# A change to a kernel

A Trainium2 kernel in Tile for eight cores. Each change is traced through the code before it is run; then its result is given, and at the end why.

## The inputs

From the reference program:

~~~python
kernel_name = 'mk_prb_d2_jaxref_r8_40acb0'
~~~

The reference program's inputs, by name, type and shape, before any split over the cores:

~~~text
L0_attn_x: bfloat16 [4, 512, 128]
L0_attn_W_disp: bfloat16 [128, 256]
L0_attn_W_val: bfloat16 [128, 128]
L0_attn_rel_pos_emb: bfloat16 [64, 16]
L0_attn_W_strain: bfloat16 [16, 16]
L0_attn_W_pos: bfloat16 [16, 16]
L0_attn_W_bond: bfloat16 [16, 1]
L0_attn_W_dmg: bfloat16 [16, 16]
L0_attn_b_dmg: bfloat16 [16]
L0_attn_W_dmg_out: bfloat16 [16, 1]
L0_attn_b_dmg_out: bfloat16 [1]
L0_attn_W_cproj: bfloat16 [128, 128]
L0_ffn_scale: bfloat16 [128]
L0_ffn_gate_w: bfloat16 [16, 128]
L0_ffn_gate_b: bfloat16 [16]
L0_ffn_mlp1_w: bfloat16 [16, 256, 128]
L0_ffn_mlp1_b: bfloat16 [16, 256]
L0_ffn_mlp2_w: bfloat16 [16, 128, 128]
L0_ffn_mlp2_b: bfloat16 [16, 128]
L1_attn_w_qkv: bfloat16 [128, 384]
L1_attn_w_out: bfloat16 [128, 128]
L1_ffn_rw1: bfloat16 [128, 512]
L1_ffn_rb1: bfloat16 [512]
L1_ffn_rw2: bfloat16 [512, 8]
L1_ffn_rb2: bfloat16 [8]
L1_ffn_W1: bfloat16 [8, 128, 512]
L1_ffn_b1: bfloat16 [8, 512]
L1_ffn_W2: bfloat16 [8, 512, 128]
L1_ffn_b2: bfloat16 [8, 128]
~~~

## The kernel

This version passes the check below. Parts that the changes do not touch are left out, as marked.

~~~python
from concourse import mybir
import concourse.bass as bass
from concourse.libnrt import PhysicalAddress, get_dma_mask_from_physical, logical_to_physical_core_id
AF = mybir.ActivationFunctionType
ALU = mybir.AluOpType
AX = mybir.AxisListType
ET = mybir.EngineType
BF = mybir.dt.bfloat16
F32 = mybir.dt.float32
I32 = mybir.dt.int32
PSUM = bass.MemoryType.PSUM
T = 512
W = 64
NH = 8
NEG = -1.0e30
# ... lines 16 to 22 stand in the diff
    return {
        "L0_attn_x": (batch, None, None),
        "L0_attn_W_disp": (None, "hbm"),
        "L0_attn_W_val": (None, "hbm"),
        "L0_attn_W_cproj": ("hbm", None),
        "L0_ffn_mlp1_w": ("hbm", None, None),
        "L0_ffn_mlp1_b": ("hbm", None),
        "L0_ffn_mlp2_w": ("hbm", None, None),
        "L0_ffn_mlp2_b": ("hbm", None),
    }
def kernel(tc, ins, outs):
    nc = tc.nc
    with (
# ... lines 36 to 46 stand in the diff
    base = arm.logical - arm.logical % 8
    return PhysicalAddress.from_phys(logical_to_physical_core_id(base + rank, arm.node_id_4), node_id=arm.node_id_4)
def _send(cc, dst, src, sem, arm, rank):
    pa = _peer(arm, rank)
    mask = get_dma_mask_from_physical(arm.pa.phys, pa.phys)
    cc.remote_dma(dst, src, remote_sem=sem, pid=pa.pnc, routing_id=pa.rid, dma_engine_mask=mask)
    return bin(mask).count("1")
def _body(tc, nc, I, out, sb, ps, recv, gath, cc):
    half_v = nc.vector.partition_id() % 2
    half_s = nc.sync.partition_id() % 2
    valD = nc.dram_tensor("valD", [(W - 1) + T, VE], BF)
    rD = nc.dram_tensor("rD", [8, T], BF)
    x1D = nc.dram_tensor("x1D", [T, 128], F32)
    def t_(shape, dt, name, **kw):
        return sb.tile(shape, dt, name=name, **kw)
    def pm(dt=F32, n=512):
        return ps.tile([128, n], dt, name="pm", tag="pm", bufs=2)
    q0, q1 = nc.sync, nc.scalar
    x_sb = t_([128, 4, 128], BF, "x_sb")
    q0.dma_start(out=x_sb[:], in_=I("L0_attn_x")[0].rearrange("(k p) c -> p k c", p=128))
# ... lines 67 to 69 left out
    q1.dma_start(out=wstr[:], in_=I("L0_attn_W_strain")[:, :].unsqueeze(0).to_broadcast([8, 16, 16]))
    wdmg = t_([128, 16], BF, "wdmg")
    q1.dma_start(out=wdmg[:], in_=I("L0_attn_W_dmg")[:, :].unsqueeze(0).to_broadcast([8, 16, 16]))
    vecs = t_([128, 3], BF, "vecs")
    q0.dma_start(out=vecs[:, 0:1], in_=I("L0_attn_W_bond")[:, :].unsqueeze(0).to_broadcast([8, 16, 1]))
    q0.dma_start(out=vecs[:, 1:2], in_=I("L0_attn_W_dmg_out")[:, :].unsqueeze(0).to_broadcast([8, 16, 1]))
    q0.dma_start(out=vecs[:, 2:3], in_=I("L0_attn_b_dmg")[:].unsqueeze(0).unsqueeze(2).to_broadcast([8, 16, 1]))
    wpos = t_([16, 8, 16], BF, "wpos")
    q0.dma_start(out=wpos[:], in_=I("L0_attn_W_pos")[:, :].unsqueeze(1).to_broadcast([16, 8, 16]))
    rel = t_([64, 16], BF, "rel")
    q0.dma_start(out=rel[:], in_=I("L0_attn_rel_pos_emb")[:, :])
    wval = t_([128, 64], BF, "wval")
    q0.dma_start(out=wval[:], in_=I("L0_attn_W_val")[:, :])
    bdo = t_([128, 1], BF, "bdo")
    q0.dma_start(out=bdo[:], in_=I("L0_attn_b_dmg_out")[:].unsqueeze(0).to_broadcast([128, 1]))
    gw = t_([16, 128], BF, "gw")
    q0.dma_start(out=gw[:], in_=I("L0_ffn_gate_w")[:, :])
    gb = t_([128, 16], BF, "gb")
    q0.dma_start(out=gb[:], in_=I("L0_ffn_gate_b")[:].unsqueeze(0).to_broadcast([128, 16]))
    fsc = t_([128, 1], BF, "fsc")
    q0.dma_start(out=fsc[:], in_=I("L0_ffn_scale")[:].unsqueeze(1))
    m1 = t_([128, 1024], BF, "m1")[:].rearrange("p (a b) -> p a b", a=8)
    q0.dma_start(out=m1, in_=I("L0_ffn_mlp1_w")[:, :, :].rearrange("e (i two) c -> i e two c", two=2)[:, :, 0, :])
    b1r = t_([8, 256], BF, "b1r")
    q0.dma_start(out=b1r[:], in_=I("L0_ffn_mlp1_b")[:, :])
    m2 = t_([128, 1024], BF, "m2")[:].rearrange("p (a b) -> p a b", a=8)
    q0.dma_start(out=m2, in_=I("L0_ffn_mlp2_w")[:, :, :].rearrange("e o i -> o e i"))
    b2r = t_([8, 128], BF, "b2r")
    q0.dma_start(out=b2r[:], in_=I("L0_ffn_mlp2_b")[:, :])
    wcp = t_([64, 128], BF, "wcp")
    q0.dma_start(out=wcp[:], in_=I("L0_attn_W_cproj")[:, :])
    wqkv = t_([128, 384], BF, "wqkv")
    q0.dma_start(out=wqkv[:], in_=I("L1_attn_w_qkv")[:, :])
    wout = t_([128, 128], BF, "wout")
    q0.dma_start(out=wout[:], in_=I("L1_attn_w_out")[:, :])
    rw1 = t_([128, 512], BF, "rw1")
    q0.dma_start(out=rw1[:], in_=I("L1_ffn_rw1")[:, :])
    rw2 = t_([128, 4, 8], BF, "rw2")
    q0.dma_start(out=rw2[:], in_=I("L1_ffn_rw2")[:, :].rearrange("(k p) e -> p k e", p=128))
    bias1 = t_([36, 128], BF, "bias1")
    q0.dma_start(out=bias1[0:32, :], in_=I("L1_ffn_b1")[:, :].rearrange("e (k f) -> (e k) f", f=128))
    q0.dma_start(out=bias1[32:36, :], in_=I("L1_ffn_rb1")[:].rearrange("(k f) -> k f", f=128))
    rb2 = t_([1, 8], BF, "rb2")
    q0.dma_start(out=rb2[:], in_=I("L1_ffn_rb2")[:].unsqueeze(0))
    fb2 = t_([8, 128], BF, "fb2")
    q0.dma_start(out=fb2[:], in_=I("L1_ffn_b2")[:, :])
    ident = t_([128, 128], BF, "ident")
    mask8 = t_([128, 8], BF, "mask8")
    nhalf = t_([128, 4], F32, "nhalf")
# ... lines 119 to 203 left out
    q0.dma_start(out=valD[0:63, :], in_=zer[0:63, :])
# ... lines 205 to 210 left out
        return bass.AP(tensor=a.tensor, offset=a.offset + t + 1 + d, ap=[list(a.ap[0]), [1, n_d], [1, n_t]])
    def s_diff(t0, nt, d0, nd, pool):
# ... lines 213 to 215 left out
        g_ = t_([128, 2048], BF, "G", bufs=3)
        G = g_[:].rearrange("p (d t) -> p d t", d=nd)
# ... lines 218 to 256 left out
    def s_bond(t0, nt, d0, nd, pre):
        lo = max(0, 64 - nd - d0) if t0 == 0 else 0
        if t0 == 384:
            G = pre
        else:
            g_ = t_([128, 2048], BF, "G", bufs=3)
            G = g_[:].rearrange("p (d t) -> p d t", d=nd)
        if lo:
            nc.vector.memset(G[:, :, 0:lo], 0.0)
        nc.scalar.activation(G[:, :, lo:], pre[:, :, lo:], AF.Gelu)
        return G
    def stream(t0, nt, ds, nd, lb, ld, radd=False):
# ... lines 269 to 274 left out
    Dl = {}
    def seg_banks():
        return (ps.tile([128, 512], F32, name="lb", tag="lb"), ps.tile([128, 512], F32, name="ld", tag="ld"))
    def softhead(g, lb, ld, half=None, d0=0, d1=W):
# ... lines 279 to 285 left out
        else:
            o = Dl[g][:].rearrange("p (c x) -> p c x", c=2)[:, :, half * 256:(half + 1) * 256]
            nc.vector.scalar_tensor_tensor(o, tz[:].rearrange("p (c x) -> p c x", c=2), -5.0,
                                           lb[:].rearrange("p (c x) -> p c x", c=2), ALU.mult, ALU.add)
    mpart = {}
    def softmax_part(d0, d1):
        m = t_([128, 8], F32, f"mp{d0}")
        nc.vector.tensor_reduce(m[:], Dl[2][:, d0 * 8:d1 * 8].rearrange("p (d h) -> p h d", h=8), AX.X, ALU.max)
        mpart[d0] = m
    def soft_early():
        L = Dl[2][:, 128:512]
        nc.vector.tensor_tensor(L.rearrange("p (d h) -> p d h", h=8), L.rearrange("p (d h) -> p d h", h=8),
                                mpart[16][:].unsqueeze(1).to_broadcast([128, 48, 8]), ALU.subtract)
    def soft_early_w():
        w_ = t_([128, 1024], BF, "Wt", bufs=2)
        nc.scalar.activation(w_[:, 128:512], Dl[2][:, 128:512], AF.Exp)
        return w_
    def soft_late(w_):
# ... lines 304 to 306 left out
        nc.vector.tensor_tensor(L[:, 0:16, :], Dl[2][:, 0:128].rearrange("p (d h) -> p d h", h=8),
                                m[:, 0, :].unsqueeze(1).to_broadcast([128, 16, 8]), ALU.subtract)
        nc.vector.tensor_tensor(L[:, 16, :], mpart[16][:], m[:, 0, :], ALU.subtract)
        nc.scalar.activation(w_[:, 512:648], L[:].rearrange("p a b -> p (a b)"), AF.Exp)
    def soft_w(g, exp=True):
        ks = ((0, 1), (2,))[g]
        n = len(ks)
        L = Dl[g][:, 0:512 * n].rearrange("p (c d h) -> p c d h", c=n, h=8)
        if g == 0:
            nc.vector.tensor_tensor(L[0:64, 0], L[0:64, 0], cm[:].unsqueeze(2).to_broadcast([64, W, 8]), ALU.add)
        m = t_([128, 2, 8], F32, "m", bufs=2)
        for c in range(n):
            nc.vector.tensor_reduce(m[:, c, :], L[:, c].rearrange("p d h -> p h d"), AX.X, ALU.max)
            nc.vector.tensor_tensor(L[:, c], L[:, c], m[:, c, :].unsqueeze(1).to_broadcast([128, W, 8]), ALU.subtract)
        w_ = t_([128, 1024], BF, "Wt", bufs=2)
        if not exp:
            return w_
# ... lines 324 to 335 stand in the diff
        PR = PR or t_([128, 32, VE], BF, "PR", bufs=2)
        for u in us_ or range(nq):
            n = 32 // nq
            us = slice(u * n, u * n + n)
            ds = slice(q * 32 + u * n, q * 32 + u * n + n)
            (eng or nc.vector).tensor_tensor(PR[:, us].rearrange("p d (e h) -> p d e h", e=9),
                                    vw[k][:, ds].rearrange("p d (e h) -> p d e h", e=9),
                                    w3[:, ds].unsqueeze(2).to_broadcast([128, n, 9, 8]), ALU.mult)
        return PR
    def soft_av(pav, PR, q, d0=0, d1=32):
        for d in range(d0, d1):
            nc.tensor.matmul(pav[:, 0:VE], ident[:], PR[:, d, :], start=(q == 0 and d == 0), stop=(q == 1 and d == 31))
    def soft_at(pav):
        ri = t_([128, 8], F32, "ri", bufs=2)
        nc.vector.reciprocal(ri[:], pav[:, 64:72])
        at = t_([128, 64], BF, "at0", bufs=2)
        nc.vector.tensor_tensor(at[:].rearrange("p (h e) -> p e h", h=8),
                                pav[:, 0:64].rearrange("p (e h) -> p e h", e=8),
                                ri[:].unsqueeze(1).to_broadcast([128, 8, 8]), ALU.mult)
        pat = pm(BF, 128)
        nc.tensor.transpose(pat[0:64, 0:128], at[:], ident[:])
        return pat
    def soft_atTc(pat):
        atT = t_([64, 128], BF, "atT", bufs=2)
        nc.vector.tensor_copy(atT[:], pat[0:64, 0:128])
        return atT
    def soft_atT(pat):
        return soft_pc(soft_atTc(pat))
    def soft_pc(atT):
        pc = pm()
        nc.tensor.matmul(pc[:, 0:128], atT[:], wcp[:], start=True, stop=True)
        return pc
    def soft_part(pc, k):
        nc.vector.tensor_tensor(part[:, k, :], pc[:, 0:128], ffo[:, k, :], ALU.add)
        nc.gpsimd.tensor_tensor(xx[:, k, :], xx[:, k, :], part[:, k, :], ALU.add)
    def soft_sum(w3, k):
        pav = pm()
        for q in range(2):
            PR = None
            for u in range(2):
                PR = soft_pr(w3, k, q, 2, PR, (u,))
                soft_av(pav, PR, q, u * 16, u * 16 + 16)
        return pav
    part = t_([128, 4, 128], BF, "part")
    ffo = t_([128, 4, 128], F32, "ffo")
    xx = t_([128, 4, 128], F32, "xx")
    def pair_half(hf):
        lb, ld = seg_banks()
# ... lines 384 to 388 left out
    def chunk_stream(k, ds, banks):
        lb, ld = banks
# ... lines 391 to 399 left out
    q0.dma_start(out=valD[63:, :].rearrange("(k p) f -> p k f", p=128), in_=vsb[:])
    vw = []
    def load_vw(k):
        v = t_([128, W, VE], BF, "vw", bufs=2)
        src = bass.AP(tensor=valD[:, :].tensor, offset=k * 128 * VE, ap=[[VE, 128], [1, W * VE]])
        q0.dma_start(out=v[:].rearrange("p a b -> p (a b)"), in_=src)
# ... lines 406 to 439 left out
    ge = t_([128, 4, 16], F32, "ge")
# ... lines 441 to 459 left out
    q0.dma_start(out=rD[:, :], in_=rT[:])
    m1T = t_([128, 8, 128], BF, "m1T")
    m2T = t_([128, 8, 128], BF, "m2T")
    for src, dst, sc_ in ((m1, m1T, 1.0), (m2, m2T, 4.0)):
# ... lines 464 to 475 left out
        q0.dma_start(out=rbc[:], in_=rD[q * 4:q * 4 + 4, :].unsqueeze(0).to_broadcast([128, 4, T]))
# ... lines 477 to 502 left out
    def l1_consts():
# ... lines 504 to 507 left out
        nc.gpsimd.affine_select(out=mask16[:], in_=mask16[:], pattern=[[8, 16]], compare_op=ALU.is_ge,
                                fill=0.0, base=7, channel_multiplier=-1)
    mask16 = t_([128, 16], BF, "mask16")
    xo = t_([128, 256], BF, "xo")
# ... lines 512 to 518 left out
    def moe_consts():
        pb = pm(BF, 128)
        nc.tensor.transpose(pb[:, 0:36], bias1[:], ident[0:36, 0:36])
        nc.vector.tensor_scalar(nbT[:], pb[:, 0:36], -1.0, None, ALU.mult)
# ... lines 523 to 525 left out
        for e in range(8):
            if e not in SA:
                nc.gpsimd.tensor_copy(bsel[:, e, :, e], bT[:, e * 4:e * 4 + 4])
    def moe_consts2():
        nc.vector.memset(one1[:], 1.0)
        pcr = pm()
        for f in range(4):
            nc.tensor.matmul(pcr[0:1, 0:8], bT[:, 32 + f:33 + f], rw2[:, f, :], start=(f == 0), stop=(f == 3))
        nc.vector.tensor_tensor(cR[:], pcr[0:1, 0:8], rb2[:], ALU.add)
    def moe_bias():
        pce = pm()
        for e in range(8):
            for f in range(4):
                nc.tensor.matmul(pce[:, 0:8], w2[e // 4][:, e % 4, f, :], bsel[:, e, f, :], start=(e == 0 and f == 0), stop=(e == 7 and f == 3))
        cET = t_([128, 8], BF, "cET")
        nc.vector.tensor_copy(cET[:], pce[:, 0:8])
        return cET
    def moe_bias2(cET):
        pct = pm(BF, 128)
# ... lines 545 to 646 stand in the diff
    gates = [t_([128, 8], F32, f"gate{j}") for j in range(2)]
    qm = {}
    def xs(tl):
        return xo[:, tl * 128:(tl + 1) * 128]
    def route_up_mm(tl):
        ph = pm()
        for f in range(4):
            nc.tensor.matmul(ph[:, f * 128:(f + 1) * 128], rw1[:, f * 128:(f + 1) * 128], xs(tl), start=True, stop=True)
        return ph
    def route_ev(ph):
        hr = t_([128, 4, 128], BF, "he", bufs=4)
        nc.vector.tensor_tensor(hr[:], ph[:].rearrange("p (a b) -> p a b", a=4),
                                nbT[:, 32:36].unsqueeze(2).to_broadcast([128, 4, 128]), ALU.max)
        return hr
    def route_up(tl):
        return route_ev(route_up_mm(tl))
    def route_score(hr):
        psc = pm()
        nc.tensor.matmul(psc[:, 0:8], one1[:], cR[:], start=True, stop=False)
        for f in range(4):
            nc.tensor.matmul(psc[:, 0:8], hr[:, f, :], rw2[:, f, :], start=False, stop=(f == 3))
        sc = t_([128, 8], F32, "sc", bufs=2)
        mx_ = t_([128, 8], F32, "mx1", bufs=2)
        zc = t_([128, 8], F32, "zc", bufs=2)
        nc.vector.tensor_copy(sc[:], psc[:, 0:8])
        nc.vector.max(mx_[:], sc[:])
        nc.vector.tensor_scalar(zc[:], sc[:], mx_[:, 0:1], None, ALU.subtract)
        return sc, mx_, zc
    def route_exp(zc, tanh):
        ge_ = t_([128, 8], F32, "ge1", bufs=2)
        if tanh:
            nc.scalar.activation(ge_[:], zc[:], AF.Tanh, scale=-0.5)
            nc.vector.tensor_scalar(ge_[:], ge_[:], 1.0, None, ALU.add)
            nc.vector.reciprocal(ge_[:], ge_[:])
            nc.vector.tensor_scalar(ge_[:], ge_[:], 2.0, -1.0, ALU.mult, ALU.add)
        else:
            nc.scalar.activation(ge_[:], zc[:], AF.Exp)
        return ge_
    def route_gate(tl, sc, mx_, ge_):
        gk = t_([128, 8], F32, "gk", bufs=2)
        nc.vector.scalar_tensor_tensor(gk[:], sc[:], mx_[:, 1:2], ge_[:], ALU.is_ge, ALU.mult)
        gs_ = t_([128, 1], F32, "gs1", bufs=2)
        nc.vector.reduce_sum(gs_[:], gk[:], AX.X)
        nc.vector.reciprocal(gs_[:], gs_[:])
        nc.vector.tensor_scalar(gates[tl][:], gk[:], gs_[:], None, ALU.mult)
    def route_gb(tl):
        gbf = t_([128, 8], BF, "gbf", bufs=2)
        nc.vector.tensor_copy(gbf[:], gates[tl][:])
        return gbf
    def route_gT(gbf):
        pgT = pm(BF, 128)
        nc.tensor.transpose(pgT[0:8, 0:128], gbf[:], ident[:])
        return pgT
    def route_gc(tl, pgT):
        nc.vector.tensor_copy(gT[:, tl * 128:(tl + 1) * 128], pgT[0:8, 0:128])
    def moe_up_mm(tl, e):
        ph = pm()
        for f in range(4):
            nc.tensor.matmul(ph[:, f * 128:(f + 1) * 128], w1[e // 4][:, e % 4, f * 128:(f + 1) * 128], xs(tl), start=True, stop=True)
        return ph
    def moe_ev(e, ph):
        he = t_([128, 4, 128], BF, "he", bufs=4)
        if e in SA:
            for f in range(4):
                nc.scalar.activation(he[:, f, :], ph[:, f * 128:(f + 1) * 128], AF.Relu, bias=pbT[:, e * 4 + f:e * 4 + f + 1])
            return he
        nc.vector.tensor_tensor(he[:], ph[:].rearrange("p (a b) -> p a b", a=4),
                                nbT[:, e * 4:e * 4 + 4].unsqueeze(2).to_broadcast([128, 4, 128]), ALU.max)
        return he
    def moe_down(e, he, tail=True):
        py = ps.tile([128, 512], F32, name="py", tag="ld") if tail else pm()
        for f in range(4):
            nc.tensor.matmul(py[:, 0:128], he[:, f, :], w2[e // 4][:, e % 4, f, :], start=(f == 0), stop=(f == 3))
        return py
    def moe_gate(tl, e, py):
        nc.vector.scalar_tensor_tensor(res[:, tl, :], py[:, 0:128], gates[tl][:, e:e + 1],
# ... lines 723 to 730 stand in the diff
    flag = t_([1, 1], I32, "flag")
    def bound():
        bm = t_([128, 128], BF, "bm")
        nc.gpsimd.memset(bm[:], 1.0)
        nc.gpsimd.affine_select(out=bm[:].rearrange("p (a b) -> p a b", b=8), in_=bm[:].rearrange("p (a b) -> p a b", b=8),
                                pattern=[[-8, 16], [0, 8]], compare_op=ALU.is_ge, fill=0.0, base=0, channel_multiplier=1)
        nc.gpsimd.affine_select(out=bm[:].rearrange("p (a b) -> p a b", b=8), in_=bm[:].rearrange("p (a b) -> p a b", b=8),
                                pattern=[[8, 16], [0, 8]], compare_op=ALU.is_ge, fill=0.0, base=7, channel_multiplier=-1)
        pg_ = pm()
        nc.tensor.matmul(pg_[:, 0:128], wqkv[:, 0:128], wqkv[:, 0:128], start=True, stop=True)
        nc.tensor.matmul(pg_[:, 128:256], wqkv[:, 128:256], wqkv[:, 128:256], start=True, stop=True)
        gq_ = t_([128, 128], F32, "tn")
        nc.vector.tensor_tensor(gq_[:], pg_[:, 0:128], bm[:], ALU.mult)
        nc.vector.tensor_tensor(gq_[:], pg_[:, 128:256], gq_[:], ALU.mult)
# ... lines 745 to 749 left out
    def bound2(rsum, bm32):
        pF = pm()
# ... lines 752 to 756 left out
        nc.vector.tensor_scalar(fl[:], fl[:], -1.0, 1.0, ALU.mult, ALU.add)
# ... lines 758 to 760 left out
    def s_tile():
        return ps.tile([128, 1024], F32, name="S", tag="D", bufs=2)
    def scores(kb, g, sub=None):
        n = N[g]
        nh = 1024 // n
        for h0_ in range(0, 16, nh):
            S = s_tile()
            for j in range(2):
                hs = slice(h0_ + j * nh // 2, h0_ + (j + 1) * nh // 2)
                o = S[:, j * 512:(j + 1) * 512]
                nc.tensor.matmul(o, kT[:, kb * 128:(kb + 1) * 128], qm[g][:, hs, :], start=True, stop=(sub is None))
                if sub is not None:
                    nc.tensor.matmul(o, sub[0], sub[1][:, hs, XS[g]], start=False, stop=True)
            nc.scalar.activation(PT_[0][:, h0_:h0_ + nh, kb, XS[g]], S[:].rearrange("p (h q) -> p h q", h=nh), AF.Exp, scale=SC)
    def zero_bank(t, n):
        nc.tensor.matmul(t[:, 0:n], zrow[:, 0:128], zrow[:, 0:n], start=True, stop=False, skip_group_check=True)
    def weighted(pO, tl, kbs):
        for kb in kbs:
            for h in range(16):
                nc.tensor.matmul(pO[:, tl * 256 + h * 9:tl * 256 + h * 9 + 9], PT_[0][:, h, kb, tl * 128:(tl + 1) * 128], va[:, kb, h, :],
                                 start=False, stop=False, skip_group_check=True)
    at = t_([128, 2, 128], BF, "at1")
    def normalise(tl, p):
        o = p[:, tl * 256:tl * 256 + 144].rearrange("p (h d) -> p h d", h=16)
        ri = t_([128, 16], F32, "ri1", bufs=2)
        nc.vector.reciprocal(ri[:], o[:, :, 8])
# ... lines 787 to 795 stand in the diff
                for j in range(2):
                    nc.tensor.matmul(S[0:n, j * 512:(j + 1) * 512], qm[g][:, hp * 2 + j, :], kT[:], start=True, stop=True)
                nc.vector.tensor_reduce(mq[0:n, i, hp * 2:hp * 2 + 2], S[0:n].rearrange("p (j k) -> p j k", j=2), AX.X, ALU.max)
            p_ = pm(BF, 128)
            nc.tensor.transpose(p_[0:16, 0:n], mq[0:n, i, :], ident[0:n, 0:n])
            nc.vector.tensor_copy(mT[:, XS[g]], p_[0:16, 0:n])
        nc.vector.tensor_tensor(mexp, mT[:].unsqueeze(1).to_broadcast([16, 16, 256]),
                                nident[0:16, 0:16].unsqueeze(2).to_broadcast([16, 16, 256]), ALU.mult)
# ... lines 804 to 810 stand in the diff
        pf = pm()
        p_ = pm(BF, 128)
        nc.tensor.transpose(p_[:, 0:128], at[:, tl, :], ident[:])
        aT = t_([128, 128], BF, "aT", bufs=2)
        nc.vector.tensor_copy(aT[:], p_[:, 0:128])
        nc.tensor.matmul(pf[:, 0:128], gT[:, tl * 128:(tl + 1) * 128], cE[:], start=True, stop=False)
        nc.tensor.matmul(pf[:, 0:128], aT[:], wout[:], start=False, stop=True)
        nc.vector.tensor_tensor(own[:, tl, :], pf[:, 0:128], res[:, tl, :], ALU.add)
# ... lines 819 to 830 stand in the diff
            if tl == 0:
                dst = out[:, hf * 128:(hf + 1) * 128, :].rearrange("b p c -> p b c")
            else:
                dst = out[:, 256:512, :].rearrange("b (p two) c -> two p b c", two=2)[hf]
            eng.dma_start(out=dst, in_=gath[tl][:, hf])
    def units(kb, g):
        nh = 1024 // N[g]
        return [(kb, g, h0_) for h0_ in range(0, 16, nh)]
    def score_mm(u):
        kb, g, h0_ = u
        nh = 1024 // N[g]
        S = s_tile()
        for j in range(2):
            nc.tensor.matmul(S[:, j * 512:(j + 1) * 512], kT[:, kb * 128:(kb + 1) * 128],
                             qm[g][:, h0_ + j * nh // 2:h0_ + (j + 1) * nh // 2, :], start=True, stop=True)
        return S
    def score_exp(u, S):
        kb, g, h0_ = u
        nh = 1024 // N[g]
        nc.scalar.activation(PT_[0][:, h0_:h0_ + nh, kb, XS[g]], S[:].rearrange("p (h q) -> p h q", h=nh), AF.Exp, scale=SC)
    SQ = []
    def score_fill(us, n=2):
        while us and len(SQ) < n:
            u = us.pop(0)
            SQ.append((u, score_mm(u)))
    def score_go(us):
        score_fill(us)
        if SQ:
            score_exp(*SQ.pop(0))
    PH, HE, PY = {}, {}, {}
    def um(j):
        PH[j] = moe_up_mm(j // 8, j % 8)
    def ev(j):
        HE[j] = moe_ev(j % 8, PH.pop(j))
    def dm(j, tail=True):
        PY[j] = moe_down(j % 8, HE.pop(j), tail)
    def gt(j):
        moe_gate(j // 8, j % 8, PY.pop(j))
# ... lines 869 to 887 left out
    va = t_([128, 4, 16, 9], BF, "va")
    kT = t_([128, T], BF, "m1")
    qm["A"] = t_([128, 16, 128], BF, "hs")
    w1, w2 = [], []
    def load_w1(q):
        w1.append(t_([128, 4, 512], BF, "hrs", bufs=2))
        q0.dma_start(out=w1[q][:], in_=I("L1_ffn_W1")[q * 4:q * 4 + 4, :, :].rearrange("e c f -> c e f"))
    def load_w2(q):
        w2.append(t_([128, 4, 4, 128], BF, "th", bufs=2))
        q0.dma_start(out=w2[q][:], in_=I("L1_ffn_W2")[q * 4:q * 4 + 4, :, :].rearrange("e (k f) o -> f e k o", f=128))
    load_w1(0)
    load_w2(0)
    for k, w3 in enumerate(w30):
        soft_part(soft_atT(soft_at(soft_sum(w3, k))), k)
# ... lines 902 to 914 left out
    def lg3(G, dmg, d0):
        s_logits(G, wd if dmg else wb, ld3 if dmg else lb3, d0, 16, 128)
# ... lines 917 to 919 left out
    def av2(PR, q, u):
        soft_av(pav, PR, q, u * 16, u * 16 + 16)
    with tc.manual_schedule(engines=ALL):
# ... lines 923 to 925 left out
        pre32 = s_pre(384, 128, 32, 16)
        G32, fs = diff3(32, True)
        softhead(1, *b2)
        exchange(0)
        lg3(G48, True, 48)
        B48 = s_bond(384, 128, 48, 16, pre48)
# ... lines 932 to 938 stand in the diff
        lg3(B48, False, 48)
        pre16 = s_pre(384, 128, 16, 16, None, (nc.vector, nc.gpsimd))
        w2_ = soft_w1b(w2_)
        w3 = w2_[:, 0:512].rearrange("p (d h) -> p d h", h=8)
        B32 = s_bond(384, 128, 32, 16, pre32)
        lg3(G32, True, 32)
        G0, fs0 = diff3(0, True)
# ... lines 946 to 1136 stand in the diff
    gather(1)
    store(1)
~~~

## The check

Each version is built for the chip and then run in the instruction-level simulator with its race detector on. The run must end, and the outputs must be finite and agree with the reference within bounds. A version can fail by a data race, a semaphore race, a deadlock, NaN or inf, wrong values, a read of memory that it has not written, or a refusal by the build. The simulator fills memory that was never written with NaN and refuses most reads of bytes that still belong to an earlier tile. Tile gives a tile its slot at its first write; tiles of one tag take their slots in the order in which the code first writes them, while other ready work may be reordered; a deadlock over slots is found when the kernel is built.

## Change 1, to the kernel above

~~~diff
--- before.py
+++ after.py
@@ -16,7 +16,7 @@
 EPS = 1e-5
 DB = 16
 VE = 72
-SA = (3, 5, 7)
+SA = (4, 6)
 SAFE_F2 = 32.0
 def input_shard_spec():
     batch = ("core_a", "core_b")
@@ -36,11 +36,11 @@
         tc.tile_pool(name="sb", bufs=1) as sb,
         tc.tile_pool(name="ps", bufs=1, space=PSUM) as ps,
     ):
-        recv = [sb.tile([128, 2, 128] if g == 0 else [128, 1, 128], BF, name=f"recv{g}") for g in range(3)]
+        recv = [sb.tile([128, 2, 128], BF, name=f"recv{g}") for g in range(2)]
         gath = [sb.tile([128, 2, 4, 128], BF, name=f"gath{j}") for j in range(2)]
         for g in gath:
             nc.vector.memset(g[:].rearrange("p a b c -> p (a b c)").bitcast(F32), 0.0)
-        with tc.collective(replica_groups=[list(range(8))], sems=5,
+        with tc.collective(replica_groups=[list(range(8))], sems=4,
                            shared_outs=[r[:] for r in recv + gath]) as cc:
             _body(tc, nc, lambda n: ins[n], outs[0], sb, ps, recv, gath, cc)
 def _peer(arm, rank):
@@ -324,12 +324,12 @@
         nc.scalar.activation(w_[:, 0:512 * n], Dl[g][:, 0:512 * n], AF.Exp)
         return [w_[:, c * 512:(c + 1) * 512].rearrange("p (d h) -> p d h", h=8) for c in range(n)]
     def soft_w1b(w_):
-        z = Dl[1][:, 0:512]
+        z = Dl[1][:, 0:256]
         nc.scalar.activation(z, z, AF.Tanh, scale=-0.5)
         nc.vector.tensor_scalar(z, z, 1.0, None, ALU.add)
         return w_
-    def soft_wh(w_, q):
-        z, o = Dl[1][:, q * 256:q * 256 + 256], w_[:, q * 256:q * 256 + 256]
+    def soft_wh(w_):
+        z, o = Dl[1][:, 0:256], w_[:, 0:256]
         nc.vector.reciprocal(z, z)
         nc.vector.tensor_scalar(o, z, 2.0, -1.0, ALU.mult, ALU.add)
     def soft_pr(w3, k, q, nq, PR=None, us_=None, eng=None):
@@ -545,102 +545,61 @@
         nc.tensor.transpose(pct[0:8, 0:128], cET[:], ident[:])
         nc.vector.tensor_tensor(cE[:], pct[0:8, 0:128], fb2[:], ALU.add)
     xT = {}
-    def l1_x1(k):
-        x1 = t_([128, 128], F32, "x1", bufs=2)
-        nc.vector.tensor_tensor(x1[:], xx[:, k, :], recv[k // 2 + k // 3][:, k if k < 2 else 0, :], ALU.add)
-        s_ = t_([128, 6], F32, "st1", bufs=2)
-        m_ = t_([128, 2], F32, "mv1", bufs=2)
-        nc.vector.bn_stats(s_[:], x1[:])
-        nc.vector.bn_aggr(m_[:], s_[:])
-        e_ = t_([128, 1], F32, "ep1", bufs=2)
-        nc.vector.tensor_scalar(e_[:], m_[:, 1:2], EPS, None, ALU.add)
-        r_ = t_([128, 1], F32, "rs1", bufs=2)
-        nc.gpsimd.tensor_tensor(r_[:], e_[:], nhalf[:, 0:1], ALU.pow)
-        q0.dma_start(out=x1D[k * 128:(k + 1) * 128, :], in_=x1[:])
-        if k == 1:
-            q0.dma_start(out=x1o[:, 0, :], in_=x1D[bass.ds(half_s * 128, 128), :])
-        elif k > 1:
-            q0.dma_start(out=x1o[(k - 2) * 64:(k - 1) * 64, 1, :],
-                         in_=x1D[k * 128:(k + 1) * 128, :].rearrange("(p two) c -> two p c", two=2)[bass.ds(half_s, 1)])
-        return x1, m_, r_
-    def l1_xn(k, x1, m_, r_):
-        x_ = t_([128, 128], BF, "xn1", bufs=2)
-        nc.vector.tensor_scalar(x_[:], x1[:], m_[:, 0:1], r_[:], ALU.subtract, ALU.mult)
-        pT = pm(BF, 128)
-        nc.tensor.transpose(pT[:, 0:128], x_[:], ident[:])
-        return pT
-    def l1_xT(k, pT):
-        if k == 0:
-            xT[0] = t_([128, 2, 128], BF, "xT1", bufs=2)
-        xt = xT[0][:, k, :] if k < 2 else t_([128, 2, 128], BF, "xT1", bufs=2)[:, 0, :]
-        nc.vector.tensor_copy(xt, pT[:, 0:128])
-        return xt
-    def l1_k(k, xt):
-        pk = pm()
-        nc.tensor.matmul(pk[:, 0:128], wqkv[:, 128:256], xt, start=True, stop=True)
-        nc.tensor.matmul(pk[:, 128:256], xt, wqkv[:, 256:384], start=True, stop=True)
-        return pk
-    def l1_kc(k, pk):
-        nc.vector.tensor_copy(kT[:, k * 128:(k + 1) * 128], pk[:, 0:128])
-    def l1_vc(k, pk):
-        nc.vector.tensor_copy(va[:, k, :, 0:8], pk[:, 128:256].rearrange("p (h d) -> p h d", h=16))
-    def l1_o(k, xt):
-        n = 128 if k == 1 else 64
-        o = 0 if k == 1 else k * 64
-        own_x = (xT[0][:, bass.ds(half_v, 1), :] if k == 1 else
-                 xt.rearrange("p (t two) -> p two t", two=2)[:, bass.ds(half_v, 1), :]).rearrange("p a c -> p (a c)")
-        nc.vector.tensor_copy(xo[:, o:o + n], own_x)
-    def l1_qm(k):
-        n = 128 if k == 1 else 64
-        o = 0 if k == 1 else k * 64
-        pq = pm()
-        nc.tensor.matmul(pq[:, 0:n], wqkv[:, 0:128], xo[:, o:o + n], start=True, stop=True)
-        qs = t_([128, 128], BF, "qs", bufs=2)
-        nc.vector.tensor_copy(qs[:, 0:n], pq[:, 0:n])
-        nc.gpsimd.tensor_tensor(qm["ABC"[k - 1]][:], qs[:, 0:n].unsqueeze(1).to_broadcast([128, 16, n]),
-                                mask16[:].unsqueeze(2).to_broadcast([128, 16, n]), ALU.mult)
-    def l1_q(k, xt):
-        l1_o(k, xt)
-        l1_qm(k)
-    def l1_in01():
-        x1 = t_([128, 2, 128], F32, "x101")
-        nc.vector.tensor_tensor(x1[:], xx[:, 0:2, :], recv[0][:], ALU.add)
-        s_ = t_([128, 2, 6], F32, "st01")
-        m_ = t_([128, 2, 2], F32, "mv01")
+    def l1_x(g):
+        x1 = t_([128, 2, 128], F32, "x1")
+        nc.vector.tensor_tensor(x1[:], xx[:, 2 * g:2 * g + 2, :], recv[g][:], ALU.add)
+        s_ = t_([128, 2, 6], F32, "st1")
+        m_ = t_([128, 2, 2], F32, "mv1")
         for k in range(2):
             nc.vector.bn_stats(s_[:, k, :], x1[:, k, :])
         for k in range(2):
             nc.vector.bn_aggr(m_[:, k, :], s_[:, k, :])
-        e_ = t_([128, 2], F32, "ep01")
+        e_ = t_([128, 2], F32, "ep1")
         nc.vector.tensor_scalar(e_[:], m_[:, :, 1], EPS, None, ALU.add)
-        r_ = t_([128, 2], F32, "rs01")
+        r_ = t_([128, 2], F32, "rs1")
         nc.gpsimd.tensor_tensor(r_[:], e_[:], nhalf[:, 0:2], ALU.pow)
-        q0.dma_start(out=x1D[0:256, :].rearrange("(k p) c -> p k c", p=128), in_=x1[:])
-        x1dma.append(q0.dma_start(out=x1o[:, 0, :], in_=x1D[bass.ds(half_s * 128, 128), :]))
+        q0.dma_start(out=x1D[g * 256:(g + 1) * 256, :].rearrange("(k p) c -> p k c", p=128), in_=x1[:])
+        if g == 0:
+            x1dma.append(q0.dma_start(out=x1o[:, 0, :], in_=x1D[bass.ds(half_s * 128, 128), :]))
+        else:
+            q0.dma_start(out=x1o[:, 1, :], in_=x1D[256:512, :].rearrange("(p two) c -> two p c", two=2)[bass.ds(half_s, 1)])
         return x1, m_, r_
     x1dma = []
-    def l1_t01a(x1, m_, r_):
-        x_ = t_([128, 2, 128], BF, "xn01")
+    def l1_t(x1, m_, r_):
+        x_ = t_([128, 2, 128], BF, "xn1")
         pT = pm(BF, 256)
         for k in range(2):
             nc.vector.tensor_scalar(x_[:, k, :], x1[:, k, :], m_[:, k, 0:1], r_[:, k:k + 1], ALU.subtract, ALU.mult)
             nc.tensor.transpose(pT[:, k * 128:(k + 1) * 128], x_[:, k, :], ident[:])
         return pT
-    def l1_t01b(pT):
-        xT[0] = t_([128, 2, 128], BF, "xT1", bufs=2)
-        nc.vector.tensor_copy(xT[0][:].rearrange("p a b -> p (a b)"), pT[:, 0:256])
-        l1_o(1, None)
-    def l1_k01():
+    def l1_xT(g, pT):
+        xT[g] = t_([128, 2, 128], BF, "xT1", bufs=2)
+        nc.vector.tensor_copy(xT[g][:].rearrange("p a b -> p (a b)"), pT[:, 0:256])
+        if g == 0:
+            nc.vector.tensor_copy(xo[:, 0:128], xT[0][:, bass.ds(half_v, 1), :].rearrange("p a c -> p (a c)"))
+        else:
+            nc.vector.tensor_copy(xo[:, 128:256], xT[1][:].rearrange("p k (t two) -> p two (k t)", two=2)[:, bass.ds(half_v, 1), :]
+                                  .rearrange("p a c -> p (a c)"))
+    def l1_kv(g):
         pk = pm()
-        nc.tensor.matmul(pk[:, 0:256], wqkv[:, 128:256], xT[0][:].rearrange("p a b -> p (a b)"), start=True, stop=True)
+        nc.tensor.matmul(pk[:, 0:256], wqkv[:, 128:256], xT[g][:].rearrange("p a b -> p (a b)"), start=True, stop=True)
         for k in range(2):
-            nc.tensor.matmul(pk[:, 256 + k * 128:384 + k * 128], xT[0][:, k, :], wqkv[:, 256:384], start=True, stop=True)
+            nc.tensor.matmul(pk[:, 256 + k * 128:384 + k * 128], xT[g][:, k, :], wqkv[:, 256:384], start=True, stop=True)
         return pk
-    def l1_kv01(pk):
-        nc.vector.tensor_copy(kT[:, 0:256], pk[:, 0:256])
-        nc.vector.tensor_copy(va[:, 0:2, :, 0:8], pk[:, 256:512].rearrange("p (k h d) -> p k h d", k=2, h=16))
-    N = {"A": 128, "B": 64, "C": 64}
-    XS = {"A": slice(0, 128), "B": slice(128, 192), "C": slice(192, 256)}
+    def l1_kvc(g, pk):
+        nc.vector.tensor_copy(kT[:, g * 256:(g + 1) * 256], pk[:, 0:256])
+        nc.vector.tensor_copy(va[:, g * 2:g * 2 + 2, :, 0:8], pk[:, 256:512].rearrange("p (k h d) -> p k h d", k=2, h=16))
+    def l1_q(g):
+        pq = pm()
+        nc.tensor.matmul(pq[:, 0:128], wqkv[:, 0:128], xo[:, g * 128:(g + 1) * 128], start=True, stop=True)
+        return pq
+    def l1_qm(g, pq):
+        qs = t_([128, 128], BF, "qs", bufs=2)
+        nc.vector.tensor_copy(qs[:], pq[:, 0:128])
+        nc.vector.tensor_tensor(qm["AB"[g]][:], qs[:].unsqueeze(1).to_broadcast([128, 16, 128]),
+                                mask16[:].unsqueeze(2).to_broadcast([128, 16, 128]), ALU.mult)
+    N = {"A": 128, "B": 128}
+    XS = {"A": slice(0, 128), "B": slice(128, 256)}
     m2_ = t_([128, 4, 128], F32, "m2")
     res, x1o = m2_[:, 0:2, :], m2_[:, 2:4, :]
     gT = t_([8, 256], BF, "gT")
@@ -723,8 +682,7 @@
                                        x1o[:, tl, :] if e == 0 else res[:, tl, :], ALU.mult, ALU.add)
     n_inc = [None]
     def exchange(g):
-        k0 = (0, 2, 3)[g]
-        src = part[:, k0:k0 + (2 if g == 0 else 1), :]
+        src = part[:, 2 * g:2 * g + 2, :]
         for arm in tc.SwitchCoreId([ET.Pool], n=512):
             n_inc[0] = _send(cc, recv[g][:], src, cc.sems[g], arm, (arm.logical % 8) ^ 1)
         cc.wait_inc(cc.sems[g], n_inc[0], acquire=[recv[g][:]])
@@ -787,9 +745,9 @@
         nc.vector.tensor_tensor(at[:, tl, :].rearrange("p (h d) -> p h d", h=16), o[:, :, 0:8],
                                 ri[:].unsqueeze(2).to_broadcast([128, 16, 8]), ALU.mult)
     def with_true_max(mexp):
-        mq = t_([128, 3, 16], BF, "mq")
+        mq = t_([128, 2, 16], BF, "mq")
         mT = t_([16, 256], BF, "mT")
-        for i, g in enumerate("ABC"):
+        for i, g in enumerate("AB"):
             n = N[g]
             for hp in range(8):
                 S = s_tile()
@@ -804,7 +762,7 @@
         one16 = t_([16, 128], BF, "one16")
         nc.vector.memset(one16[:], 1.0)
         for kb in range(4):
-            for g in "ABC":
+            for g in "AB":
                 scores(kb, g, (one16[:], mexp))
     own = t_([128, 2, 128], BF, "own")
     def final(tl):
@@ -819,12 +777,12 @@
     def gather(tl):
         for arm in tc.SwitchCoreId([ET.Pool], n=512):
             r = arm.logical % 8
-            _send(cc, gath[tl][:, r % 2, r // 2, :], own[:, tl, :], cc.sems[3 + tl], arm, 0)
+            _send(cc, gath[tl][:, r % 2, r // 2, :], own[:, tl, :], cc.sems[2 + tl], arm, 0)
             if r == 0:
                 tot = 0
                 for q in range(8):
                     tot += bin(get_dma_mask_from_physical(_peer(arm, q).phys, arm.pa.phys)).count("1")
-                cc.wait_inc(cc.sems[3 + tl], tot, acquire=[gath[tl][:]])
+                cc.wait_inc(cc.sems[2 + tl], tot, acquire=[gath[tl][:]])
     def store(tl):
         for hf in range(2):
             eng = nc.sync if hf == 0 or tl == 0 else nc.scalar
@@ -932,7 +890,7 @@
         run(fs)
         G16, fs = diff3(16, True)
         w2_ = soft_w(1, False)
-        ln01 = l1_in01()
+        ln01 = l1_x(0)
         with tc.issue_after(x1dma[0].ins):
             load_vw(3)
             load_w2(1)
@@ -946,191 +904,158 @@
         lg3(B32, False, 32)
         run(fs)
         B16 = s_bond(384, 128, 16, 16, pre16)
-        soft_wh(w2_, 0)
-        pT = l1_t01a(*ln01)
-        pav = s_tile()
+        soft_wh(w2_)
+        pT = l1_t(*ln01)
+        pav2 = s_tile()
         PRa = soft_pr(w3, 2, 0, 2, None, (0,))
-        l1_t01b(pT)
-        av2(PRa, 0, 0)
+        l1_xT(0, pT)
+        soft_av(pav2, PRa, 0, 0, 16)
         soft_pr(w3, 2, 0, 2, PRa, (1,))
-        pk = l1_k01()
+        pq = l1_q(0)
         lg3(G16, True, 16)
-        av2(PRa, 0, 1)
-        l1_kv01(pk)
+        l1_qm(0, pq)
         pre0 = s_pre(384, 128, 0, 16, None, (nc.vector, nc.gpsimd))
-        l1_qm(1)
-        soft_wh(w2_, 1)
+        pk = l1_kv(0)
+        for d in range(16, 32):
+            nc.tensor.matmul(pav2[:, 0:VE], ident[:], PRa[:, d, :], start=False, stop=(d == 31))
+        l1_kvc(0, pk)
+        avc = t_([128, VE], BF, "avc")
+        nc.vector.tensor_copy(avc[:], pav2[:, 0:VE])
         lg3(B16, False, 16)
         ph = route_up_mm(0)
         run(fs0)
         softhead(2, *b3, d0=16)
-        PRb = soft_pr(w3, 2, 1, 2, None, (0,))
-        hr = route_ev(ph)
-        av2(PRb, 1, 0)
-        soft_pr(w3, 2, 1, 2, PRb, (1,))
-        B0 = s_bond(384, 128, 0, 16, pre0)
-        lg3(G0, True, 0)
         softmax_part(16, W)
         soft_early()
-        we = soft_early_w()
-        av2(PRb, 1, 1)
-        pat = soft_at(pav)
-        atT = soft_atTc(pat)
-        pc = soft_pc(atT)
-        soft_part(pc, 2)
-        exchange(1)
+        hr = route_ev(ph)
+        B0 = s_bond(384, 128, 0, 16, pre0)
+        us = units(0, "A") + units(1, "A")
+        score_fill(us)
+        lg3(G0, True, 0)
+        sc, mx_, zc = route_score(hr)
+        um(0)
+        ev(0)
         AR2 = t_([128, 32768], BF, "AR")
         PT_.append(AR2[:, 0:16384].rearrange("p (h k q) -> p h k q", h=16, k=4))
-        for i, g_ in enumerate("BC"):
-            qm[g_] = AR2[:, 16384 + i * 1024:16384 + (i + 1) * 1024].rearrange("p (h q) -> p h q", h=16)
+        qm["B"] = AR2[:, 16384:18432].rearrange("p (h q) -> p h q", h=16)
         mexp = AR2[0:16, 20480:24576].rearrange("p (h q) -> p h q", h=16)
-        us = units(0, "A") + units(1, "A") + units(2, "A")
-        score_fill(us, 1)
+        we = soft_early_w()
+        nc.scalar.activation(w2_[:, 256:512], Dl[1][:, 256:512], AF.Exp)
         lg3(B0, False, 0)
-        w3 = we[:, 0:512].rearrange("p (d h) -> p d h", h=8)
-        PRb = soft_pr(w3, 3, 1, 2, None, (1,), nc.gpsimd)
-        PRa = soft_pr(w3, 3, 0, 2, None, (1,))
-        sc, mx_, zc = route_score(hr)
+        w33 = we[:, 0:512].rearrange("p (d h) -> p d h", h=8)
+        PRb = soft_pr(w33, 3, 1, 2, None, (1,), nc.gpsimd)
+        PR2 = soft_pr(w3, 2, 1, 2, None, (1,), nc.gpsimd)
+        PRa = AR2[:, 24576:24576 + 32 * VE].rearrange("p (d e) -> p d e", e=VE)
+        soft_pr(w33, 3, 0, 2, PRa, (1,))
         pav = pm()
         for d in range(16, 32):
             nc.tensor.matmul(pav[:, 0:VE], ident[:], PRa[:, d, :], start=(d == 16), stop=False)
         softhead(2, *b3, d1=16)
         softmax_part(0, 16)
         soft_late(we)
+        um(1)
+        ev(1)
         ge_ = route_exp(zc, False)
-        soft_pr(w3, 3, 1, 2, PRb, (0,))
-        score_fill(us)
+        soft_pr(w33, 3, 1, 2, PRb, (0,))
+        soft_pr(w3, 2, 1, 2, PR2, (0,))
+        wl = we[:, 512:640].rearrange("p (d h) -> p d h", h=8)
+        soft_pr(wl, 3, 0, 2, PRa, (0,))
         for d in range(32):
             nc.tensor.matmul(pav[:, 0:VE], ident[:], PRb[:, d, :], start=False, stop=(d == 31))
-        wl = we[:, 512:640].rearrange("p (d h) -> p d h", h=8)
-        PRc = t_([128, 32, VE], BF, "PR", bufs=2)
-        soft_pr(wl, 3, 0, 2, PRc, (0,))
-        ln2 = l1_x1(2)
-        um(0)
-        ev(0)
-        nc.vector.tensor_tensor(PRc[:, 16, :].rearrange("p (e h) -> p e h", e=9), pav[:, 0:VE].rearrange("p (e h) -> p e h", e=9),
+        score_go(us)
+        pav2 = ps.tile([128, 512], F32, name="py", tag="ld")
+        nc.tensor.matmul(pav2[:, 0:VE], ident[:], avc[:], start=True, stop=False)
+        for d in range(16):
+            nc.tensor.matmul(pav2[:, 0:VE], ident[:], PR2[:, d, :], start=False, stop=False)
+        nc.vector.tensor_tensor(PRa[:, 16, :].rearrange("p (e h) -> p e h", e=9), pav[:, 0:VE].rearrange("p (e h) -> p e h", e=9),
                                 we[:, 640:648].unsqueeze(1).to_broadcast([128, 9, 8]), ALU.mult)
-        pav = pm()
+        pav = ps.tile([128, 512], F32, name="pO", tag="lb")
         for d in range(17):
-            nc.tensor.matmul(pav[:, 0:VE], ident[:], PRc[:, d, :], start=(d == 0), stop=(d == 16))
-        score_go(us)
+            nc.tensor.matmul(pav[:, 0:VE], ident[:], PRa[:, d, :], start=(d == 0), stop=(d == 16))
+        for d in range(16, 32):
+            nc.tensor.matmul(pav2[:, 0:VE], ident[:], PR2[:, d, :], start=False, stop=(d == 31))
         pat = soft_at(pav)
+        pat2 = soft_at(pav2)
         atT = soft_atTc(pat)
         pc = soft_pc(atT)
+        atT = soft_atTc(pat2)
+        pc2 = soft_pc(atT)
         soft_part(pc, 3)
-        pT = l1_xn(2, *ln2)
-        score_go(us)
-        xt = l1_xT(2, pT)
-        l1_o(2, xt)
-        pk = l1_k(2, xt)
-        l1_kc(2, pk)
-        l1_vc(2, pk)
-        l1_qm(2)
-        route_gate(0, sc, mx_, ge_)
-        um(1)
-        ev(1)
+        soft_part(pc2, 2)
+        exchange(1)
         score_go(us)
         um(2)
+        route_gate(0, sc, mx_, ge_)
+        ev(2)
         pO = ps.tile([128, 512], F32, name="pO", tag="lb")
         zero_bank(pO, 512)
-        exchange(2)
-        us += units(0, "B") + units(1, "B") + units(2, "B") + units(3, "A") + units(3, "B")
-        us += units(0, "C") + units(1, "C") + units(2, "C") + units(3, "C")
         fr = nc.values_load(flag[0:1, 0:1], min_val=0, max_val=1)
-        score_go(us)
-        dm(0)
-        ln3 = l1_x1(3)
-        score_go(us)
-        pT = l1_xn(3, *ln3)
-        gt(0)
-        score_go(us)
-        dm(1)
-        xt = l1_xT(3, pT)
-        ev(2)
-        pk = l1_k(3, xt)
-        gt(1)
-        score_go(us)
-        l1_kc(3, pk)
-        l1_o(3, xt)
-        um(3)
-        dm(2)
-        l1_vc(3, pk)
-        ev(3)
-        gt(2)
-        score_go(us)
-        ph = route_up_mm(1)
-        hr = route_ev(ph)
-        l1_qm(3)
-        cET = moe_bias()
-        um(4)
-        dm(3)
-        score_go(us)
-        ev(4)
-        gt(3)
-        sc, mx_, zc = route_score(hr)
-        um(5)
-        dm(4)
-        ge_ = route_exp(zc, False)
-        score_go(us)
-        ev(5)
-        gb0 = route_gb(0)
-        gt(4)
-        weighted(pO, 0, (0,))
-        um(6)
-        score_go(us)
-        moe_bias2(cET)
-        dm(5)
-        ev(6)
-        route_gate(1, sc, mx_, ge_)
-        pg0 = route_gT(gb0)
-        gt(5)
-        gb1 = route_gb(1)
-        um(7)
-        score_go(us)
-        dm(6)
-        route_gc(0, pg0)
-        weighted(pO, 0, (1,))
-        ev(7)
-        gt(6)
-        pg1 = route_gT(gb1)
-        um(8)
-        score_go(us)
-        dm(7)
-        route_gc(1, pg1)
-        weighted(pO, 0, (2,))
-        ev(8)
-        gt(7)
-        um(9)
-        j = 8
-        while SQ or us:
+        done = set()
+        st_ = {}
+        def av(tl, kb):
+            done.add((tl, kb))
+            weighted(pO, tl, (kb,))
+        def h_x():
+            st_["ln"] = l1_x(1)
+        def h_t():
+            st_["pT"] = l1_t(*st_["ln"])
+        def h_o():
+            l1_xT(1, st_["pT"])
+            st_["pk"] = l1_kv(1)
+        def h_k():
+            l1_kvc(1, st_["pk"])
+            st_["pq"] = l1_q(1)
+        def h_q():
+            l1_qm(1, st_["pq"])
+            us.extend(units(2, "A") + units(3, "A"))
+            for kb in range(4):
+                us.extend(units(kb, "B"))
+            score_fill(us)
+        def h_r():
+            st_["ph"] = route_up_mm(1)
+            st_["hr"] = route_ev(st_["ph"])
+        def h_s():
+            st_["sc"] = route_score(st_["hr"])
+            st_["ge"] = route_exp(st_["sc"][2], False)
+            st_["cET"] = moe_bias()
+        def h_g():
+            route_gate(1, st_["sc"][0], st_["sc"][1], st_["ge"])
+            moe_bias2(st_["cET"])
+            st_["gb"] = [route_gb(0), route_gb(1)]
+        def h_gT(tl):
+            route_gc(tl, route_gT(st_["gb"][tl]))
+        hooks = [None, h_x, None, h_t, h_o, h_k, h_q, h_r, h_s, h_g, lambda: h_gT(0), lambda: h_gT(1)]
+        j = 0
+        while j < 16 or SQ or us:
             score_go(us)
-            dm(j)
-            ev(j + 1)
-            gt(j)
-            if j + 2 < 16:
-                um(j + 2)
+            if j < 16:
+                dm(j)
+                if j + 3 < 16:
+                    um(j + 3)
+                gt(j)
+                if j + 3 < 16:
+                    ev(j + 3)
+            if j < len(hooks) and hooks[j]:
+                hooks[j]()
+            if 2 <= j < 4:
+                av(0, j - 2)
+            if j == 9:
+                av(0, 2)
+            if j == 11:
+                av(0, 3)
+            if j in (13, 15):
+                av(1, (j - 13) // 2)
             j += 1
     with tc.If(fr > 0):
         zero_bank(pO, 512)
         with_true_max(mexp)
-        weighted(pO, 0, (0, 1, 2))
+        for tl, kb in sorted(done):
+            weighted(pO, tl, (kb,))
     with tc.manual_schedule(engines=ALL):
-        fins = [lambda: weighted(pO, 0, (3,)), lambda: normalise(0, pO), lambda: weighted(pO, 1, (0, 1)), lambda: final(0),
-                lambda: weighted(pO, 1, (2, 3)), lambda: normalise(1, pO)]
-        while j < 16:
-            dm(j)
-            if fins:
-                fins.pop(0)()
-            if j + 1 < 16:
-                ev(j + 1)
-            gt(j)
-            if fins:
-                fins.pop(0)()
-            if j + 2 < 16:
-                um(j + 2)
-            j += 1
-        for f in fins:
-            f()
+        normalise(0, pO)
+        weighted(pO, 1, [kb for kb in range(4) if (1, kb) not in done])
+        final(0)
+        normalise(1, pO)
         final(1)
     gather(0)
     store(0)
~~~

### Trace

1. Hunks in order.
- `SA` goes from (3, 5, 7) to (4, 6): which experts take the ScalarE Relu.
- `recv` becomes two [128, 2, 128] tiles, `sems` 5 to 4.
- `soft_w1b` and `soft_wh` shrink to columns 0:256 of `Dl[1]`.
- The layer-1 input helpers become `l1_x`, `l1_t`, `l1_xT`, `l1_kv`, `l1_kvc`, `l1_q`, `l1_qm`; `N`/`XS` keep A and B only.
- `exchange` sends two blocks of `part`; `gather` uses `cc.sems[2 + tl]`.
- `with_true_max` loops over "AB".
- The main schedule is rewritten: `pav2`, `avc`, `PR2`, `PRa` inside `AR2`, a `hooks` list driven by `j`, a new tail.

2. Semaphores. Exchanges use `cc.sems[0]` and `[1]`, gathers `[2]` and `[3]`; four in all, `sems=4`. `exchange(1)` sends `part[:, 2:4, :]` into `recv[1]`, both [128, 2, 128]. `l1_x(1)` reads `recv[1][:]` after `acquire=[recv[g][:]]`. No index is used twice.

3. Bias of `SA`. An expert outside `SA` gets `max(ph, -b)` and a `bsel` copy; one inside gets `Relu` with `pbT`. Both tests read the same tuple, so the split stays consistent. The fills of `pbT` and `bsel` are on left-out lines.

4. Weights of group 1. Is each half of `w2_` written before use? `soft_wh(w2_)` writes 0:256, read as d 0..31 by the first `PRa`. Columns 256:512 come from `nc.scalar.activation(w2_[:, 256:512], Dl[1][:, 256:512], AF.Exp)`, and `PR2` with q=1 reads d 32..63 after it. The two halves use the same exponential, since 2/(1+tanh(-z/2)) - 1 equals exp(z). The Exp now reads `Dl[1]` after `softhead(2, *b3, d0=16)`. Whether `Dl[2]` shares a slot with `Dl[1]` stands on left-out lines; open.

5. PSUM banks. `pm` has two banks, `lb` and `ld` one each, `D` two tiles of two banks: 8. First `pav2` takes a D slot; `avc` copies it out before `score_fill(us)` needs both D slots. The second `pav2` (tag `ld`) and `pav` (tag `lb`) are first written after `softhead(2, *b3, d1=16)`, the last printed reader of `b3`. Their matmuls interleave but lie in different banks, so neither `start=True` clears the other's bits; the Trainium skill's PSUM page limits that clear to the output's bank and written quadrants. `avc` seeds through an identity matmul with `start=True`, which is a PE write. This accumulation holds.

6. `pm` rotation: `psc`, `ph0`, `pav`, `ph1`, `pat`, `pat2`, `pc`, `pc2`, `ph2`. `pat` takes the slot of `ph1`, read by `ev(1)`. `pat2` takes that of `pav`, already read into `PRa[:, 16, :]`. `pc` needs `pat`, read by `soft_atTc(pat)`; `pc2` needs `pat2`, read likewise; `ph2` needs `pc`, read by `soft_part(pc, 3)`. In the loop, at j=4 `um(7)` takes the slot of `ph6`, read by `ev(6)` at j=3, while `pT` keeps the other until `l1_xT`. No cycle here.

7. `AR2` layout: PT 0:16384, `qm["B"]` 16384:18432 = 16·128, `mexp` 20480:24576, `PRa` 24576:26880. All lie inside 32768 and are disjoint. The release of any older `AR` tile is on left-out lines.

8. Token order of g=1. `xo` column k·64+t is token 256+128k+2t+half. `x1o[:, 1, :]` row p is token 256+2p+half. With p = 64k+t they agree. Merging `(k t)` has strides 128 and 2·64, so it is one step of 2.

9. Score units. `units(kb, g)` now gives 2 each. The four of A, kb 0 and 1, are exponentiated by two `score_go` before the loop, then j=0 and j=1. `av(0, 0)` at j=2 and `av(0, 1)` at j=3 come later. `h_q` at j=6 adds 12 units. Their exps run j=7..18: 2A at 7 and 8, 3A at 9 and 10, 0B at 11 and 12, 1B at 13 and 14, 2B at 15 and 16, 3B at 17 and 18. `av(0,2)` at 9, `av(0,3)` at 11, `av(1,0)` at 13 and `av(1,1)` at 15 each follow their exps; (1,2) and (1,3) fall to the tail after the loop.

10. `he`, four buffers. Around `h_r` the sequence is he8, he9, he10, hr, he11. At j=8 `dm(8)` precedes `ev(11)`, freeing he8; he12 at j=9 takes the slot of hr, read by `route_score` at j=8. These close.

11. MoE gates. `gt(j)` calls `moe_gate(j // 8, j % 8, ...)`, which takes `gates[tl][:, e:e + 1]` as its scalar. For tl=0, `route_gate(0, ...)` stands before the loop, so `gt(0)`..`gt(7)` read written bytes. Who writes `gates[1]`? Only `route_gate(1, ...)`, through `nc.vector.tensor_scalar(gates[tl][:], ...)`, and it is now called in `h_g`. In `hooks` the positions are 0 None, 1 `h_x`, 2 None, 3 `h_t`, 4 `h_o`, 5 `h_k`, 6 `h_q`, 7 `h_r`, 8 `h_s`, 9 `h_g`.

12. Running j=8: `score_go(us)`, `dm(8)`, `um(11)`, `gt(8)`, `ev(11)`, then `hooks[8]()` = `h_s`. `gt(8)` is `moe_gate(1, 0, ...)` and reads `gates[1][:, 0:1]`. At j=9 `gt(9)` reads `gates[1][:, 1:2]`, and only afterwards does `h_g` write the tile. Could the scheduler move the write ahead? Dependencies follow program order, so this read has no producer, and the later write is a write after read. The removed schedule called `route_gate(1, sc, mx_, ge_)` before `gt(5)`. The tile also has no slot before its first write.

13. Other reads at that point: `x1o[:, 1, :]` is loaded by `l1_x(1)` at j=1, before `gt(8)`. `gT` is written at j=10 and 11, before `final`. `cE` is written in `h_g`, also before `final`. Only `gates[1]` is early.

14. Weighing. `gt(8)` and `gt(9)` use `gates[1]` one and two calls before anything writes it, on every schedule. The unseen questions of `Dl` and old `AR` slots are only possible faults. The forecast is a read of memory never written, met either when the tile without a slot is read or as NaN-filled bytes in the simulator; it ranks first under the unwritten-read class.

Verdict before the run: it reads memory that it has not written, or goes out of bounds (chance of passing: 3 in 100).

### Result

The version read memory that it had not written, or went out of bounds.

~~~text
concourse.bass_interp.WorkerFailure: Worker process crashed during simulation: 3 (exit code 1), 4 (exit code 1)
Worker 3 raised RuntimeError: Attempt to read data for sbuf tensor gate1_639 (id: 116) accessed memory that's uninitialized
(The other workers' errors are in this exception's `raised`, and on stderr.)
~~~

## Trying a fix

Steps 11 and 12 found this: worker 3's RuntimeError names gate1_639 (id 116), the tile `gates[1]`, read by `gt(8)` at j=8 while `h_g` in `hooks` writes it only at j=9. The repair must finish `route_gate(1, ...)` by j=7; dropping both `None` entries does so and keeps the hooks' order.

~~~diff
--- before.py
+++ after.py
@@ -1025,5 +1025,5 @@
         def h_gT(tl):
             route_gc(tl, route_gT(st_["gb"][tl]))
-        hooks = [None, h_x, None, h_t, h_o, h_k, h_q, h_r, h_s, h_g, lambda: h_gT(0), lambda: h_gT(1)]
+        hooks = [h_x, h_t, h_o, h_k, h_q, h_r, h_s, h_g, lambda: h_gT(0), lambda: h_gT(1)]
         j = 0
         while j < 16 or SQ or us:
~~~

`h_g` now runs at j=7, before `gt(8)`. `h_q` moves to j=4, so its 12 exps run at j=5..16, still ahead of each `av`. `hr` takes the `he` slot freed by `dm(5)` and is read at j=6, before `ev(10)` takes it. Each `pm` tile held between hooks leaves one slot for `um`. The remaining risk is a fault that the crash hid, in the tail, in left-out lines or in the values. Chance of passing: 80 in 100.

The patched version passed the check.

The pass confirms that writing `gates[1]` at j=7, ahead of `gt(8)`, cures the fault in the simulator; the patched version was not run on a chip. The patch gives up the two empty passes, so `h_x` runs one pass sooner after `exchange(1)`, at j=0 instead of j=1, and `h_t` comes in the very next pass; the later hooks run two passes sooner. By the code, keeping them and calling `h_r`, `h_s` and `h_g` together at position 7 would also do.

## Why change 1 failed

A tile's read is ordered behind a write only if that write stands earlier in program order; a later write becomes a write after read and cannot supply it. The replaced schedule was protected by calling `route_gate(1, sc, mx_, ge_)` before its `gt(5)`.

By the code a chip would be harmed (not run): the outputs of experts 0 and 1 for `tl` 1 would be scaled by leftover SBUF contents and accumulated into `res[:, 1, :]`.

The trace in hindsight. The forecast was right. Step 11 decided it by asking who writes `gates[1]` and listing the positions in `hooks`; step 12 ran j=8 and j=9.

Step 14's "one and two calls" is in the wrong order: `gt(8)` is two `gt` calls before the write and `gt(9)` is one. Recounted for the failing version, and holding: 12 late score units with exps at j=7 to 18, `PRa` ending at 26880, eight PSUM banks, and `he12` at j=9 on the slot of `hr`. In the patched version those exps run at j=5 to 16.

Steps 3, 4 and 7 left points on unprinted lines: the fills of `pbT` and `bsel` (the `bsel` copies for experts outside `SA` are printed, in `moe_consts`), the slots of `Dl`, and the older `AR` tile. The patched version keeps those lines and passes, so in the simulator they do no harm. The message also settles the alternative that step 14 left open: the build accepted the early read, and the simulator met it as uninitialized SBUF.

To carry over. When straight-line calls are moved into a list indexed by the loop counter, find for each tile the hook that first writes it, and compare its position with the first pass that reads it, counting whether hooks run before or after the reads in a pass.
